# A change to a kernel

A Trainium2 kernel in raw Bass. Each change is traced through the code before it is run; then its result is given, and at the end why.

## The inputs

From the reference program:

~~~python
kernel_name = 'mk_seq_postln_d1_jaxref_r4_1a40e1'
_drawn_inputs = setup_inputs
def setup_inputs(seed: int=0):
    np.random.seed(seed)
    _w = jnp.asarray
    def _L0_attn_setup():
        import jax, jax.numpy as jnp
        import numpy as np
        import math
        B, N, E, D = (4, 2048, 256, 64)
        key = jax.random.key(seed)
        kx, kq, kk, kv, ko = jax.random.split(key, 5)
        x = jax.random.normal(kx, (B, N, E), dtype=jnp.float32)
        wq = jnp.sign(jax.random.normal(kq, (D, E), dtype=jnp.float32)) / math.sqrt(E)
        wk = jnp.sign(jax.random.normal(kk, (D, E), dtype=jnp.float32)) / math.sqrt(E)
        wv = jnp.sign(jax.random.normal(kv, (D, E), dtype=jnp.float32)) / math.sqrt(E)
        wo = jnp.sign(jax.random.normal(ko, (E, D), dtype=jnp.float32)) / math.sqrt(D)
        return {'x': x, 'wq': wq, 'wk': wk, 'wv': wv, 'wo': wo}
    _L0_attn_in = _L0_attn_setup()
    def _L0_ffn_setup():
        import jax, jax.numpy as jnp
        import numpy as np
        D_IN, D_HID = (256, 1024)
        def _ternary(key, shape):
            return jax.random.randint(key, shape, -1, 2).astype(jnp.float32)
        def _tlin(x, w, s):
            return jnp.einsum('bsi,oi->bso', x, w) * s
        key = jax.random.key(seed)
        ks = jax.random.split(key, 12)
        inv = lambda fan: 1.0 / np.sqrt(fan).astype(np.float32)
        return {'x': jax.random.normal(ks[0], (4, 512, D_IN), dtype=jnp.float32), 'w1_w': _ternary(ks[1], (D_HID, D_IN)), 'w1_s': jax.random.uniform(ks[2], (D_HID,), dtype=jnp.float32) * inv(D_IN), 'w2_w': _ternary(ks[3], (D_HID, D_IN)), 'w2_s': jax.random.uniform(ks[4], (D_HID,), dtype=jnp.float32) * inv(D_IN), 'h1_w': _ternary(ks[5], (D_HID, D_HID)), 'h1_s': jax.random.uniform(ks[6], (D_HID,), dtype=jnp.float32) * inv(D_HID), 'h2_w': _ternary(ks[7], (D_HID, D_HID)), 'h2_s': jax.random.uniform(ks[8], (D_HID,), dtype=jnp.float32) * inv(D_HID), 'w3_w': _ternary(ks[9], (D_IN, D_HID)), 'w3_s': jax.random.uniform(ks[10], (D_IN,), dtype=jnp.float32) * inv(D_HID)}
    _L0_ffn_in = _L0_ffn_setup()
    _d = {'L0_attn_x': _L0_attn_in['x'], 'L0_attn_wq': _L0_attn_in['wq'], 'L0_attn_wk': _L0_attn_in['wk'], 'L0_attn_wv': _L0_attn_in['wv'], 'L0_attn_wo': _L0_attn_in['wo'], 'L0_ffn_w1_w': _L0_ffn_in['w1_w'], 'L0_ffn_w1_s': _L0_ffn_in['w1_s'], 'L0_ffn_w2_w': _L0_ffn_in['w2_w'], 'L0_ffn_w2_s': _L0_ffn_in['w2_s'], 'L0_ffn_h1_w': _L0_ffn_in['h1_w'], 'L0_ffn_h1_s': _L0_ffn_in['h1_s'], 'L0_ffn_h2_w': _L0_ffn_in['h2_w'], 'L0_ffn_h2_s': _L0_ffn_in['h2_s'], 'L0_ffn_w3_w': _L0_ffn_in['w3_w'], 'L0_ffn_w3_s': _L0_ffn_in['w3_s']}
    _x0 = _d['L0_attn_x']
    _d['L0_attn_x'] = jax.random.normal(jax.random.fold_in(jax.random.key(seed), 1), (1, 4096, 256), dtype=_x0.dtype)
    del _x0
    return _d
def setup_inputs(seed=0):
    import zlib
    import numpy as np
    out = dict(_drawn_inputs(seed))
    spreads = {}
    factors = {'L0_ffn_w1_w': 8.0,
     'L0_ffn_w1_s': 8.0,
     'L0_ffn_w2_w': 8.0,
     'L0_ffn_w2_s': 8.0,
     'L0_ffn_h1_w': 8.0,
     'L0_ffn_h1_s': 8.0,
     'L0_ffn_h2_w': 8.0,
     'L0_ffn_h2_s': 8.0,
     'L0_ffn_w3_w': 8.0,
     'L0_ffn_w3_s': 8.0}
    for name, (base, spread) in spreads.items():
        noise = np.random.default_rng([zlib.crc32(name.encode()), seed]).standard_normal(out[name].shape)
        drawn = base * np.exp(spread * noise) if base else spread * noise
        out[name] = jnp.asarray(drawn.astype(out[name].dtype))
    for name, factor in factors.items():
        out[name] = (out[name] * factor).astype(out[name].dtype)
    return out
~~~

## The kernel

This version passes the check below. Parts that the changes do not touch are left out, as marked.

~~~python
import math
import concourse.bass as bass
from concourse import mybir
from contextlib import ExitStack
P = 128
TOK, E, D, HID = 4096, 256, 64, 1024
BLK = 512
NB = TOK // BLK
NP = NB // 2
TPB = BLK // P
EC = E // P
HC = HID // P
HALF = HID // 2
KH = HC // 2
EPS = 1e-5
CTX_SCALE = math.sqrt(3.0 / D)
NCST = 3
WCH = 1024
W1_AT, W2_AT = 0, EC * HID
NPROD = 7
USES = 18
# ... lines 22 to 29 stand in the diff
    return sum(2 if kind == "sums" else 1 for kind, _ in BIT_ORDER[:upto])
# ... lines 31 to 37 stand in the diff
def homes(p, l):
    a, b, c, d, e, f = quarters(p)
    return (a, b, c, d, e, f) if l == 0 else (f, e, b, a, c, d)
def slot_of(p, u):
    return (u - 2 if p == NP - 1 and u >= 16 else u) % SLOTS
def operand_home(p, u):
    if u < 2 * NPROD:
        x11, x21, x12, x22, t2, _ = homes(p, u // NPROD)
        return (x11, x21, t2, x11, x21, x12, x22)[u % NPROD]
    x11, x21, _, _, t2, c11 = homes(p, 1)
    return (c11, t2, x11, x21)[u - 2 * NPROD]
def build(nc, xT_in, xr_in, wkv_src, wq_in, wo_in, w1_in, w2_in, h1_in, h2_in, w3_src, sc_in, s3_in, out):
    f32, f32r, i32, u16 = mybir.dt.float32, mybir.dt.float32r, mybir.dt.int32, mybir.dt.uint16
    ALU, ACT, AX = mybir.AluOpType, mybir.ActivationFunctionType, mybir.AxisListType
    ctx = ExitStack()
    with ctx:
        def sem(name):
            return ctx.enter_context(nc.semaphore(name))
# ... lines 56 to 58 left out
        def sb(name, shape, dt=f32):
            at = top[0]
            top[0] = at + -(-math.prod(shape[1:]) * width[dt] // 32) * 32
            assert top[0] <= nc.sbuf_usable_end
            return nc.alloc_sbuf_tensor_at(name, shape, dt, offset=at)
        def over(name, at, shape, dt=f32):
            return nc.alloc_sbuf_tensor_at(name, shape, dt, offset=at)
        w12 = sb("w12", [P, 2 * EC * HID], f32r)
        w3_at = top[0]
        w3 = sb("w3", [P, HC, E], f32r)
        ring = sb("ring", [P, SLOTS, KH, HALF], f32r)
        q_at = top[0]
# ... lines 71 to 73 left out
        r_at = top[0]
        R = [sb(f"R{i}", [P, 2, KH, BLK], f32r) for i in range(SLOTS)]
        xr = sb("xr", [P, 4, TPB * E])
        x1T_at = top[0]
        x1T = [sb(f"x1T{i}", [P, 2, EC, BLK], f32r) for i in range(2)]
        qs_at = top[0]
        qs = [sb(f"qs{i}", [P, BLK], f32r) for i in range(2)]
        sg_at = top[0]
# ... lines 82 to 88 stand in the diff
        ones = sb("ones", [P, 1])
        nhalf = sb("nhalf", [P, TPB])
        eps = sb("eps", [P, TPB])
        nones = sb("nones", [P, TPB])
        shift = sb("shift", [P, 2, TPB])
        st = [sb(f"st{i}", [P, 2, TPB, 6]) for i in range(2)]
        mv = [sb(f"mv{i}", [P, 2, TPB, 2]) for i in range(2)]
# ... lines 96 to 110 stand in the diff
        unit = [over(f"unit{i}", unit_at[i], [P, 4, HALF]) for i in range(NU)]
        beside = [over(f"beside{i}", beside_at[i], [P, HALF]) for i in range(NU)]
        scaled = U[:, 1, 2:4, :].rearrange("p a n -> p (a n)").rearrange("p (t e) -> p t e", e=E)
        ps = ctx.enter_context(nc.psum_tensor("ps", [P, 8, BLK], f32))
        A, B = 0, 4
        w12_dram = nc.dram_tensor("w12_dram", (P, 2 * EC * HID), f32, kind="Internal").ap()
        q_dram = nc.dram_tensor("q_dram", (P, NB - 4, BLK), f32, kind="Internal").ap()
        w3_dram = nc.dram_tensor("w3_dram", (P, HC * E), f32, kind="Internal").ap()
        combos = nc.dram_tensor("combos", (P, 2, NPROD, KH, HALF), f32, kind="Internal").ap()
        combo_of = (5, 6, 0, 4, 3, 1, 2)
# ... lines 121 to 126 stand in the diff
        w3_relayed, w3_in = sem("w3_relayed"), sem("w3_in")
        unit_in = [sem(f"unit_in{i}") for i in range(NU)]
        unit_out = [sem(f"unit_out{i}") for i in range(NU)]
# ... lines 130 to 132 left out
        combo_step, combos_made, bits_done = sem("combo_step"), sem("combos_made"), sem("bits_done")
        flagsum, fsum_done, flag_done = sem("flagsum"), sem("fsum_done"), sem("flag_done")
        kv_ready, kv_out = sem("kv_ready"), sem("kv_out")
        et_ready, et_out = sem("et_ready"), sem("et_out")
        t1_ready, t1_hi, t1_lo = sem("t1_ready"), sem("t1_hi"), sem("t1_lo")
        q_ready, qhi_done, qlo_done = sem("q_ready"), sem("qhi_done"), sem("qlo_done")
        op_tile, op_ready, tr_ready = sem("op_tile"), sem("op_ready"), sem("tr_ready")
# ... lines 140 to 154 left out
        tile_sum = [sem(f"tile_sum{i}") for i in range(2)]
# ... lines 156 to 179 left out
        def rows_bank(b):
            if b < NB - 2:
                return A + 2 * (b % 2)
            return B + 2 * (b % 2)
        def rows_of(b):
            at = rows_bank(b)
# ... lines 186 to 196 stand in the diff
            sources = (h1_in, h2_in)
            def load_xT(f):
                sp.dma_start(xT[f][:, :], xT_in[:, f * TPB * E:(f + 1) * TPB * E]).then_inc(xT_here[f], 16)
            def store_q(b):
                sp.wait_ge(q_raw, b - 1)
                sp.dma_start(q_dram[:, b - 4, :], q_stage[b - 4][:, :]).then_inc(q_stored, 16)
            def load_q(b):
                sp.wait_ge(q_stored, 16 * (NB - 4))
                sp.dma_start(xr[:, b % 4, 0:BLK], q_dram[:, b - 4, :]).then_inc(xf_in[b % 4], 16)
            def load_rows(b):
                sp.dma_start(xr[:, b % 4, :], xr_in[:, b * TPB * E:(b + 1) * TPB * E]).then_inc(xf_in[b % 4], 16)
            def relay_w12(i):
                at = i * EC * HID
                sp.dma_start(w12_dram[:, at:at + EC * HID], (w1_in, w2_in)[i]).then_inc(w12_relayed[i], 16)
            def load_w12(i):
                at = i * EC * HID
                sp.wait_ge(w12_relayed[i], 16)
                sp.dma_start(w12[:, at:at + EC * HID].bitcast(f32), w12_dram[:, at:at + EC * HID]).then_inc(w12_in[i], 16)
# ... lines 215 to 223 left out
            def store_unit(i):
                sp.wait_ge(combos_made, i + 1)
                sp.dma_start(combos[:, i // KH, 0:4, i % KH, :], unit[i][:, :, :]).then_inc(unit_out[i], 16)
                sp.dma_start(combos[:, i // KH, 4, i % KH, :], beside[i][:, :]).then_inc(unit_out[i], 16)
            def load_ring(g):
                L, n = g // NPROD, g % NPROD
                if g >= SLOTS:
                    sp.wait_ge(prod, n_prod((g - SLOTS) // NPROD, (g - SLOTS) % NPROD, KH - 1))
                if L < 2 and n == 0:
                    sp.wait_ge(hidden_relayed[L], 32)
                if L < 2 and n == 2:
                    for i in range(L * KH, (L + 1) * KH):
                        sp.wait_ge(unit_out[i], UNIT_STORED)
                sp.dma_start(ring[:, g % SLOTS, :, :].bitcast(f32), combos[:, L % 2, combo_of[n], :, :]).then_inc(ring_in[g % SLOTS], 16)
            def store_block(b):
                if b == NB - 2:
                    sp.wait_ge(tail_norm, TPB)
                else:
                    sp.wait_ge(norm_done[1], b + 1)
                sp.dma_start(out[:, b * TPB * E:(b + 1) * TPB * E], xr[:, b % 4, :]).then_inc(stored[b % 2], 16)
# ... lines 244 to 250 stand in the diff
                sp.dma_start(dst, src).then_inc(cst_in, 16)
            relay_w12(0)
# ... lines 253 to 315 left out
            for q in range(TPB):
                sp.wait_ge(*((tile_norm[1], q + 1) if q < TPB - 1 else (last_norm[1], 1)))
                at = (NB - 1) * TPB * E + q * E
                sp.dma_start(out[:, at:at + E], xr[:, 3, q * E:(q + 1) * E]).then_inc(stored[1], 16)
            sp.wait_ge(stored[0], NP * 16)
            sp.wait_ge(stored[1], (NP - 1 + TPB) * 16)
        @block.gpsimd
        def _(pool):
# ... lines 324 to 329 left out
            nc.gpsimd.memset(eps[:, :], EPS).then_inc(made, 1)
            nc.gpsimd.memset(nones[:, :], -1.0).then_inc(made, 1)
# ... lines 332 to 338 stand in the diff
                    pool.wait_ge(op_ready, 1)
                if i >= 6:
                    pool.wait_ge(h_made, 2 * HC)
                nc.gpsimd.tensor_tensor(beside[i][:, :], w11, w21, ALU.subtract).then_inc(combo_step, 1)
                pool.wait_ge(combo_step, 3 * i + 1)
# ... lines 344 to 354 stand in the diff
                nc.gpsimd.tensor_tensor(ve[ln][:, k, :], mv[ln][:, k, :, 1], eps[:, :], ALU.add).then_inc(ve_done[ln], 1)
                pool.wait_ge(ve_done[ln], n)
                nc.gpsimd.tensor_tensor(rstd[ln][:, k, :], ve[ln][:, k, :], nhalf[:, :], ALU.pow).then_inc(rstd_done[ln], 1)
            def lo_of_last(c):
# ... lines 359 to 361 left out
                nc.gpsimd.tensor_tensor(r[:, 1, c, :], quarter[operand_home(p, u)][:, c, :], r[:, 0, c, :].bitcast(f32),
                                        ALU.subtract).then_inc(lo_tail, 1)
            def shift_of_block():
# ... lines 365 to 367 left out
                pool.wait_ge(rstd_done[1], NB - 1)
# ... lines 369 to 373 left out
            def inverse_deviation_tilewise(ln):
                for q in range(TPB):
                    pool.wait_ge(tile_aggr[ln], q + 1)
                    nc.gpsimd.tensor_tensor(ve[ln][:, ln, q:q + 1], mv[ln][:, ln, q, 1:2], eps[:, 0:1], ALU.add).then_inc(tile_ve[ln], 1)
                    pool.wait_ge(tile_ve[ln], q + 1)
                    nc.gpsimd.tensor_tensor(rstd[ln][:, ln, q:q + 1], ve[ln][:, ln, q:q + 1], nhalf[:, 0:1], ALU.pow).then_inc(tile_rstd[ln], 1)
                    if q < ACT_TILES[ln]:
                        shift_of_tile(ln, q)
# ... lines 382 to 386 left out
            def differences(p, l):
                L = 2 * p + l
                x11, _, x12, x22, t2 = (quarter[i] for i in homes(p, l)[:5])
                for c in range(KH):
# ... lines 391 to 399 left out
                    else:
                        pool.wait_ge(unit_out[0], UNIT_STORED)
                        pool.wait_ge(bits_done, n_bits("sums", 0))
                    nc.gpsimd.tensor_tensor(t2[:, c, :], x22[:, c, :], x12[:, c, :], ALU.subtract).then_inc(t_done, 1)
            def further_differences(p, l):
                L, u0 = 2 * p + l, NPROD * l
                x11, x21, _, _, t2 = (quarter[i] for i in homes(p, l)[:5])
                for c in range(KH):
                    pool.wait_ge(lo_done, n_split(p, u0, c))
                    pool.wait_ge(t_done, n_t(L, 2 * c + 1))
                    nc.gpsimd.tensor_tensor(x11[:, c, :], t2[:, c, :], x11[:, c, :], ALU.subtract).then_inc(t_done, 1)
                for c in range(KH):
# ... lines 412 to 420 stand in the diff
            combine(3)
            for p in range(NP):
# ... lines 423 to 443 left out
        def _(act):
            taken = [0]
            def bits(src, s, col):
                if taken[0]:
                    act.wait_ge(bits_done, taken[0])
                taken[0] += 1
# ... lines 450 to 455 stand in the diff
            def bits_of_whole(i):
                act.wait_ge(unit_in[i], 16)
                bits(unit[i][:, 0:3:2, :].bitcast(u16).rearrange("p a (n two) -> p a n two", two=2)[:, :, :, 0], 1 + i // KH, 3 * (i % KH))
            def bits_of_sums(i, parts=range(2)):
                act.wait_ge(combos_made, i + 1)
                if 0 in parts:
                    bits(low_halves(unit[i][:, :, :].rearrange("p a n -> p (a n)")), 1 + i // KH, 3 * (i % KH) + 1)
                if 1 in parts:
                    bits(low_halves(beside[i][:, :]), 1 + i // KH, 3 * (i % KH) + 2)
# ... lines 465 to 467 left out
            def raw_q(b):
                act.wait_ge(q_ready, b + 1)
                nc.scalar.copy(xr[:, b, 0:BLK] if b < 4 else q_stage[b - 4][:, :], ps[:, Q_BANK[b], :]).then_inc(q_raw, 1)
# ... lines 471 to 517 left out
            def hi(p, u, c):
# ... lines 519 to 523 left out
                elif u < NPROD:
                    beta, at = {0: (2 * p, 0), 1: (2 * p, KH), 6: (2 * p + 1, KH)}[n]
# ... lines 526 to 572 left out
            def hidden(p, l):
# ... lines 574 to 619 left out
                for j in range(KH):
                    gelu(p, l, 3, j)
                    if l == 0:
                        hi(p, u0 + 8, j)
# ... lines 624 to 672 stand in the diff
                if p < NP - 1:
                    beta = 2 * p + 2
                    for j in range(HC):
                        silu(beta, j, B)
# ... lines 677 to 690 left out
        def _(dve):
            def flag_out(s):
                dve.wait_ge(flagsum, s + 1)
                nc.vector.tensor_reduce(fsum[:, s:s + 1], flag_at(s), AX.X, ALU.max).then_inc(fsum_done, 1)
                dve.wait_ge(fsum_done, s + 1)
                nc.vector.tensor_scalar(flag[:, s:s + 1], fsum[:, s:s + 1], 0.0, None, ALU.is_gt).then_inc(flag_done, 1)
            def lo_of_q(b):
                lower = slice(D, 2 * D)
# ... lines 699 to 704 stand in the diff
                    nc.vector.tensor_tensor(x1T[b % 2][:, 1, c, :], ps[:, bank + c, :], x1T[b % 2][:, 0, c, :].bitcast(f32),
                                            ALU.subtract).then_inc(trlo_done, 1)
            def residual1(b, bank):
                dve.wait_ge(op_ready, b)
                dve.wait_ge(xf_in[b % 4], xf_rows(b))
                nc.vector.tensor_tensor(xr[:, b % 4, :], ps[:, bank:bank + 2, :].rearrange("p a n -> p (a n)"),
# ... lines 711 to 721 left out
            def stats(ln, b, n, tiles=range(TPB)):
# ... lines 723 to 729 left out
                for q in tiles:
                    last = nc.vector.bn_stats(st[ln][:, b % 2, q, :], y[:, q, :])
# ... lines 732 to 735 left out
                for q in range(TPB):
                    last = nc.vector.bn_aggr(mv[ln][:, b % 2, q, :], st[ln][:, b % 2, q, :])
                last.then_inc(aggr_done[ln], 1)
            def normalise(ln, b, n):
                y = xr[:, b % 4, :].rearrange("p (t e) -> p t e", e=E)
                dve.wait_ge(rstd_done[ln], n)
                for q in range(TPB):
                    last = nc.vector.tensor_scalar(y[:, q, :], y[:, q, :], mv[ln][:, b % 2, q, 0:1], rstd[ln][:, b % 2, q:q + 1],
# ... lines 744 to 769 left out
            def hidden(p, l):
# ... lines 771 to 801 left out
                for j in range(KH + 1):
                    if j < KH:
                        add_fourth(L, j)
                    if L == 0 and j == 1:
                        residual1(a, B)
                    if L == 0 and j == KH - 1:
                        residual1(b, B + 2)
                    if j > 0:
                        lo(p, u0 + 7, j - 1)
                if l == 0 and p > 0 and more:
# ... lines 812 to 820 stand in the diff
                if l == 1 and not more:
                    residual2(NB - 2)
# ... lines 823 to 835 left out
            for f in range(NB):
                dve.wait_ge(kv_ready, f + 1)
# ... lines 838 to 849 stand in the diff
            def normalised_tilewise(ln, b, add):
                y = xr[:, b % 4, :].rearrange("p (t e) -> p t e", e=E)
                for q in range(TPB):
                    add(q, y[:, q, :]).then_inc(tile_sum[ln], 1)
                    dve.wait_ge(tile_sum[ln], q + 1)
# ... lines 855 to 857 left out
                for q in range(ACT_TILES[ln], TPB):
                    dve.wait_ge(tile_rstd[ln], q + 1)
                    nc.vector.tensor_scalar(y[:, q, :], y[:, q, :], mv[ln][:, ln, q, 0:1], rstd[ln][:, ln, q:q + 1],
                                            ALU.subtract, ALU.mult).then_inc(last_norm[ln], 1)
            def attention_residual(q, y):
                dve.wait_ge(op_tile, q + 1)
                return nc.vector.tensor_tensor(y, ps[:, q, 0:E], y, ALU.add)
            def down_residual(q, y):
                dve.wait_ge(w3b, NP - 1 + q + 1)
                nc.vector.tensor_tensor(scaled[:, q, :], tail_rows(q), s3b[:, :], ALU.mult).then_inc(tile_scaled, 1)
                dve.wait_ge(tile_scaled, q + 1)
                return nc.vector.tensor_tensor(y, scaled[:, q, :], y, ALU.add)
            dve.wait_ge(xf_in[0], xf_rows(0))
            normalised_tilewise(0, 0, attention_residual)
            lo_of_transposed(0, 6)
            residual1(1, 4)
            dve.wait_ge(cst_in, 16 * NCST)
            for j in range(HC):
                gate(0, 0, j, A)
# ... lines 877 to 884 left out
            for j in range(HC):
                if j == KH:
                    dve.wait_ge(q_stored, 16 * (NB - 4))
                gate(0, 1, j, A)
                if j == 0:
                    lo(0, 0, KH - 1)
# ... lines 891 to 897 stand in the diff
                if p < NP - 1:
                    beta = 2 * p + 2
                    for j in range(HC):
                        gate(p + 1, beta, j, B)
# ... lines 902 to 911 left out
                    for c in range(KH):
                        lo(p + 1, 1, c)
# ... lines 914 to 931 stand in the diff
                    pe.wait_ge(x_first, 16)
                else:
                    pe.wait_ge(xT_here[f], 16)
                if f >= 2:
                    pe.wait_ge(kv_out, f - 1)
                xt = xT[f].rearrange("p (t c n) -> p t c n", c=EC, t=TPB)
                for q in range(TPB):
                    if f == 0 and q == 1:
                        pe.wait_ge(xT_here[0], 16)
                    for c in range(EC):
                        last = nc.tensor.matmul(ps[:, f % 2, q * P:(q + 1) * P], xt[:, q, c, :], wkv[:, c, :],
                                                start=c == 0, stop=c == EC - 1)
                last.then_inc(kv_ready, 1)
            def energy(f):
                pe.wait_ge(kv_out, f + 1)
                for q in range(TPB):
                    k, v = kv[f % 2][:, q * P:q * P + D], kv[f % 2][:, q * P + D:(q + 1) * P]
                    last = nc.tensor.matmul(ps[0:D, 2, 0:D], v, k, start=(f == 0 and q == 0),
                                            stop=(f == NB - 1 and q == TPB - 1))
                last.then_inc(et_ready, 1)
# ... lines 952 to 954 left out
            def attention_tile(b, q, to):
                for part in range(2):
                    if b == 0 and q == 0:
                        pe.wait_ge((t1_hi, t1_lo)[part], 1)
                    last = nc.tensor.matmul(to, qs[b % 2][:, q * P:(q + 1) * P], T1s[:, part, :], start=part == 0, stop=part == 1)
                return last
            def attention_out(b, to):
                pe.wait_ge(qlo_done, b + 1)
                for q in range(TPB):
                    last = attention_tile(b, q, to(q))
                last.then_inc(op_ready, 1)
            def transposed_tile(b, q, bank):
                y = xr[:, b % 4, :].rearrange("p (t e) -> p t e", e=E)
                for c in range(EC):
                    last = nc.tensor.transpose(ps[:, bank + c, q * P:(q + 1) * P], y[:, q, c * P:(c + 1) * P], ident[:, :])
                return last
            def transposes(b, bank):
                pe.wait_ge(norm_done[0], b)
                for q in range(TPB):
# ... lines 974 to 983 stand in the diff
            def exact(ap):
                return ap
            def plain(ap):
                return ap.bitcast(f32)
            def stages_from(s, stages):
                if s == len(stages):
                    return
                load_flag(s)
                with pe.If(inexact[s] == 0):
                    stages[s](exact)
                    stages_from(s + 1, stages)
                with pe.Else():
                    for n in range(s, len(stages)):
                        pe.wait_ge(flag_done, n + 1)
                        stages[n](plain)
# ... lines 999 to 1009 left out
            def l1(beta, base, view, side=None):
                for t in range(2 * HC):
                    j, at = t // 2, (W1_AT, W2_AT)[t % 2]
# ... lines 1013 to 1015 left out
                    for n in range(2 * EC):
                        c, part = (n % EC, n // EC) if t == 0 else (n // 2, n % 2)
# ... lines 1018 to 1020 left out
                        last = nc.tensor.matmul(ps[:, base + t % 4, :], w, view(x1T[beta % 2][:, part, c, :]),
# ... lines 1022 to 1025 left out
            def bank_free(p, l, n, j):
# ... lines 1027 to 1047 left out
                elif n == 5:
                    pe.wait_ge(add_done, n_add(L, 0, j))
                    if p < NP - 1 and l == 1 and j == 0:
                        pe.wait_ge(trlo_done, EC * (2 * p + 4))
                else:
                    pe.wait_ge(add_done, n_add(L, 1, j))
            def product(p, l, n, view):
                L, u = 2 * p + l, NPROD * l + n
                g = NPROD * L + n
                bank = B if n in (0, 2, 3, 4) else A
# ... lines 1058 to 1064 stand in the diff
                    for k in range(KH):
                        if j == 0:
                            pe.wait_ge(lo_done, n_split(p, u, k))
                        w = view(ring[:, g % SLOTS, k, j * P:(j + 1) * P])
                        for part in range(2):
                            last = nc.tensor.matmul(ps[:, bank + j, :], w, view(R[slot_of(p, u)][:, part, k, :]),
                                                    start=n in (0, 1, 5) and k == 0 and part == 0,
                                                    stop=n in (1, 4, 6) and k == KH - 1 and part == 1, skip_group_check=True)
                    last.then_inc(prod, 1)
            def hidden(p, l, view):
                L = 2 * p + l
                more = p < NP - 1
                a, b = 2 * p + 2, 2 * p + 3
                for n in range(4):
                    product(p, l, n, view)
                if more and l == 1:
                    for i in range(2):
                        pe.wait_ge(add_done, n_add(L, 0, 2 * i + 1))
                        transposes(a + i, A + 2 * i)
                product(p, l, 4, view)
                product(p, l, 5, view)
                if l == 0 and more:
                    for i in range(2):
                        pe.wait_ge(gelu_done, n_gelu(L, 1, 2 * i + 1))
# ... lines 1089 to 1095 stand in the diff
                product(p, l, 6, view)
            def w3_half(b, half, view):
                p, u = b // 2, 14 + 2 * (b % 2) + half
                at = {14: 0, 15: KH, 16: KH, 17: 0}[u]
# ... lines 1100 to 1107 left out
                for k in range(KH):
                    pe.wait_ge(lo_done, n_split(p, u, k))
                    w = view(w3[:, at + k, :])
                    for q in range(TPB):
                        for part in range(2):
                            last = nc.tensor.matmul(rows_of(b)[:, q, :], view(slot[:, part, k, q * P:(q + 1) * P]), w,
# ... lines 1114 to 1121 left out
            def w3_last(view):
                p, L = NP - 1, 2 * NP - 1
                def tile(u, q):
                    first = u == 16
                    slot, at = R[slot_of(p, u)], KH if first else 0
                    if first:
                        pe.wait_ge(*((gelu_done, n_gelu(L, 1, 2 + q)) if q < 2 else (add_done, n_add(L, 2, q - 2))))
                    for k in range(KH):
                        if q == 0:
                            pe.wait_ge(*((lo_tail, k + 1) if first else (lo_done, n_split(p, 16, k))))
                        for part in range(2):
                            last = nc.tensor.matmul(tail_rows(q), view(slot[:, part, k, q * P:(q + 1) * P]), view(w3[:, at + k, :]),
                                                    start=first and k == 0 and part == 0, stop=not first and k == KH - 1 and part == 1,
                                                    skip_group_check=True)
                    if not first:
                        last.then_inc(w3b, 1)
                for u, q in ((16, 0), (16, 1), (16, 2), (17, 0), (16, 3), (17, 1), (17, 2), (17, 3)):
                    tile(u, q)
            pe.wait_ge(zeros_made, 1)
# ... lines 1141 to 1167 stand in the diff
            def attention_half(h):
                pe.wait_ge(qlo_done, 2)
                pe.wait_ge(q_raw, 4 + h)
# ... lines 1171 to 1189 stand in the diff
                        pe.wait_ge(trlo_done, EC)
                        transposes(1, 6)
# ... lines 1192 to 1202 stand in the diff
                        hidden(p, 0, view)
                        hidden(p, 1, view)
                    if p < NP - 1:
                        l1(2 * p + 2, B, view)
                        w3_half(2 * p, 0, view)
                        w3_half(2 * p, 1, view)
                        w3_half(2 * p + 1, 0, view)
                        l1(2 * p + 3, B, view)
# ... lines 1211 to 1217 stand in the diff
def kernel(**inputs):
    import numpy as np
# ... lines 1220 to 1245 left out
~~~

## The check

Each version is built for the chip and then run in the instruction-level simulator with its race detector on. The run must end, and the outputs must be finite and agree with the reference within bounds. A version can fail by a data race, a semaphore race, a deadlock, NaN or inf, wrong values, a read of memory that it has not written, or a refusal by the build. The simulator fills memory that was never written with NaN and refuses most reads of bytes that still belong to an earlier tile.

## Change 1, to the kernel above

~~~diff
--- before.py
+++ after.py
@@ -22,8 +22,8 @@
 SLOTS = 3
 NU = 2 * KH
 BITS = 3 * KH
-BIT_ORDER = [("whole", 0), *[("w12", i) for i in range(4)], ("whole", 1), ("sums", 0), ("sums", 1),
-             ("whole", 2), ("whole", 3), ("sums", 2), ("sums", 3), ("whole", 4), ("whole", 5), ("sums", 4),
+BIT_ORDER = [("wq", 0), ("whole", 0), *[("w12", i) for i in range(4)], ("whole", 1), ("whole", 2), ("sums", 0), ("whole", 3),
+             ("sums", 1), ("sums", 2), ("sums", 3), ("whole", 4), ("whole", 5), ("sums", 4),
              ("whole", 6), ("whole", 7), ("sums", 5), ("sums", 6), ("sums", 7), ("w3", 0), ("w3", 1)]
 def n_bits(what, i):
     upto = BIT_ORDER.index((what, i)) + 1
@@ -31,7 +31,8 @@
 WARM_START = 7
 TR1_AFTER = 4
 ACT_TILES = (2, 3)
-Q_BETWEEN = 5
+Q_BETWEEN = 4
+FLAGS = 5
 Q_BANK = (4, 5, 6, 7, 5, 4, 5, 3)
 def quarters(p):
     return (0, 1, 2, 3, 4, 5) if p % 2 == 0 else (1, 0, 3, 2, 5, 4)
@@ -82,7 +83,6 @@
         sg = sb("sg", [P, 2, BLK])
         junk = sb("junk", [P, 2 * WCH], mybir.dt.uint8)
         T1s = sb("T1s", [2 * D, 2, E], f32r)
-        wq = sb("wq", [P, EC, 2 * D])
         s3b = sb("s3b", [P, E])
         sc = sb("sc", [P, 4, HC])
         ident = sb("ident", [P, P])
@@ -96,15 +96,19 @@
         ve = [sb(f"ve{i}", [P, 2, TPB]) for i in range(2)]
         rstd = [sb(f"rstd{i}", [P, 2, TPB]) for i in range(2)]
         lowf = sb("lowf", [P, 4, BITS])
-        fsum = sb("fsum", [1, 4])
-        flag = sb("flag", [1, 4], i32)
+        fsum = sb("fsum", [1, FLAGS])
+        flag = sb("flag", [1, FLAGS], i32)
         kv = [over(f"kv{i}", q_at + 2048 * i, [P, BLK]) for i in range(2)]
         wkv = over("wkv", q_at + 4096, [P, EC, 2 * D])
         wo = over("wo", q_at + 5120, [D, E])
         ET = over("ET", q_at + 6144, [D, 2, D])
         zeros = over("zeros", q_at + 8192, [P, BLK], mybir.dt.bfloat16)
         q_stage = [over(f"q_stage{i}", q_at + 3 * 8192 + 2048 * i, [P, BLK]) for i in range(NB - 4)]
+        wq = over("wq", q_at + 2 * 8192, [P, EC, 2 * D])
+        wqr = over("wqr", q_at + 2 * 8192 + 1024, [P, EC, 2 * D], f32r)
         xT = [over(f"xT{f}", r_at + 4096 * f, [P, TPB * E]) for f in range(NB)]
+        xhi = [over(f"xhi{i}", x1T_at + 4096 * i, [P, EC, BLK], f32r) for i in range(4)]
+        xlo = [over(f"xlo{f}", r_at + 4096 * f, [P, TPB * E], f32r) for f in range(NB)]
         t2_at, c11_at = q_at + 4 * 8192, q_at + 5 * 8192
         unit_at = (t2_at, r_at + 2 * 16384, r_at + 2 * 16384 + 8192, u_at, u_at + 8192, w3_at, x1T_at, x1T_at + 8192)
         beside_at = (c11_at, c11_at + 2048, c11_at + 4096, c11_at + 6144, qs_at, qs_at + 2048, sg_at + 2048, sg_at)
@@ -121,6 +125,7 @@
         wkv_in, wq_here, cst_in, x_first = sem("wkv_in"), sem("wq_in"), sem("cst_in"), sem("x_first")
         xT_here = [sem(f"xT_in{f}") for f in range(NB)]
         q_raw, q_stored = sem("q_raw"), sem("q_stored")
+        wq_rounded, xhi_done, xlo_done = sem("wq_rounded"), sem("xhi_done"), sem("xlo_done")
         xf_in = [sem(f"xf_in{i}") for i in range(4)]
         w12_relayed = [sem(f"w12_relayed{i}") for i in range(2)]
         w12_in = [sem(f"w12_in{i}") for i in range(2)]
@@ -186,11 +191,13 @@
             return ps[:, at:at + 2, :].rearrange("p a n -> p (a n)").rearrange("p (t e) -> p t e", e=E)
         def tail_rows(q):
             return ps[:, (B + 2, B + 3, A, A + 1)[q], 0:E]
+        def tiles_of(x):
+            return x.rearrange("p (t c n) -> p c t n", c=EC, t=TPB)
         def low_halves(ap):
             return ap.bitcast(u16).rearrange("p (n two) -> p n two", two=2)[:, :, 0]
         def flag_at(s):
-            bank = (A + 3, B + 3, B + 3, B)[s]
-            return ps[0:1, bank, 0:(4 * BITS if s == 3 else BITS)]
+            bank = (A + 3, A + 3, B + 3, B + 3, B)[s]
+            return ps[0:1, bank, 0:(1, BITS, BITS, BITS, 4 * BITS)[s]]
         block = ctx.enter_context(nc.Block())
         @block.sync
         def _(sp):
@@ -244,7 +251,6 @@
             sp.dma_start(xT[0][:, 0:E], xT_in[:, 0:E]).then_inc(x_first, 16)
             sp.dma_start(xT[0][:, E:TPB * E], xT_in[:, E:TPB * E]).then_inc(xT_here[0], 16)
             load_xT(1)
-            sp.dma_start(wq[:, :, :], wq_in).then_inc(wq_here, 16)
             for f in range(2, NB):
                 load_xT(f)
             for dst, src in ((wo[:, :], wo_in), (sc[:, :, :], sc_in), (s3b[:, :], s3_in.partition_broadcast(P))):
@@ -332,7 +338,7 @@
             nc.gpsimd.memset(lowf[:, :, :], 0.0).then_inc(made, 1)
             pool.wait_ge(made, 7)
             def combine(i):
-                w11, w21, _, w22 = (unit[i][:, a, :] for a in range(4))
+                w11, w21, w12_, w22 = (unit[i][:, a, :] for a in range(4))
                 pool.wait_ge(unit_in[i], 16)
                 pool.wait_ge(bits_done, n_bits("whole", i))
                 if i in (4, 5):
@@ -344,11 +350,8 @@
                 nc.gpsimd.tensor_tensor(w21, w21, w22, ALU.add).then_inc(combo_step, 1)
                 pool.wait_ge(combo_step, 3 * i + 2)
                 nc.gpsimd.tensor_tensor(w11, w21, w11, ALU.subtract).then_inc(combo_step, 1)
-                if i != 1:
-                    last_sum(i)
-            def last_sum(i):
                 pool.wait_ge(combo_step, 3 * i + 3)
-                nc.gpsimd.tensor_tensor(unit[i][:, 2, :], unit[i][:, 2, :], unit[i][:, 0, :], ALU.subtract).then_inc(combos_made, 1)
+                nc.gpsimd.tensor_tensor(w12_, w12_, w11, ALU.subtract).then_inc(combos_made, 1)
             def inverse_deviation(ln, n):
                 k = (n - ln) % 2
                 pool.wait_ge(aggr_done[ln], n)
@@ -412,9 +415,8 @@
                     pool.wait_ge(lo_done, n_split(p, u0 + 1, c))
                     nc.gpsimd.tensor_tensor(x21[:, c, :], x21[:, c, :], t2[:, c, :], ALU.subtract).then_inc(t_done, 1)
             combine(0)
+            inverse_deviation_tilewise(0)
             combine(1)
-            inverse_deviation_tilewise(0)
-            last_sum(1)
             inverse_deviation(0, 1)
             pool.wait_ge(norm_done[0], 1)
             combine(2)
@@ -450,6 +452,15 @@
                 n = math.prod(src.shape[1:])
                 dst = junk[:, 0:n] if len(src.shape) == 2 else junk[:, 0:n].rearrange("p (a n) -> p a n", a=src.shape[1])
                 nc.scalar.activation(dst, src, ACT.Copy, accum_out=lowf[:, s, col:col + 1]).then_inc(bits_done, 1)
+            def bits_of_wq():
+                bits(low_halves(wq[:, :, :].rearrange("p c n -> p (c n)")), 0, BITS - 1)
+            def high_x(f):
+                act.wait_ge(xT_here[f], 16)
+                if f == 0:
+                    act.wait_ge(x_first, 16)
+                if f >= 4:
+                    act.wait_ge(q_ready, f - 3)
+                nc.scalar.copy(xhi[f % 4].rearrange("p c (t n) -> p c t n", t=TPB), tiles_of(xT[f])).then_inc(xhi_done, 1)
             def bits_of_w12(i):
                 act.wait_ge(w12_in[i // EC], 16)
                 bits(low_halves(w12[:, i * WCH:(i + 1) * WCH]), 0, i)
@@ -624,49 +635,61 @@
                     elif not more:
                         hi(p, u0 + 10, j)
             nc.scalar.dma_start(wkv[:, :, :], wkv_src).then_inc(wkv_in, 16)
+            nc.scalar.dma_start(wq[:, :, :], wq_in).then_inc(wq_here, 16)
             act.wait_ge(made, 7)
             nc.scalar.activation(rstd[1][:, 0, 0:1], ones[:, :], ACT.Silu)
+            act.wait_ge(wq_here, 16)
+            bits_of_wq()
+            nc.scalar.copy(wqr[:, :, :], wq[:, :, :]).then_inc(wq_rounded, 1)
+            for f in range(4):
+                high_x(f)
             hi_of_q(0)
+            high_x(4)
             hi_of_q(1)
+            high_x(5)
+            raw_q(2)
+            high_x(6)
+            raw_q(3)
+            high_x(7)
             bits_of_whole(0)
-            raw_q(2)
-            raw_q(3)
-            for i in range(4):
-                bits_of_w12(i)
-            raw_q(4)
-            bits_of_whole(1)
-            bits_of_sums(0, range(1))
+            bits_of_w12(0)
+            bits_of_w12(1)
             act.wait_ge(t1_ready, 1)
             nc.scalar.activation(T1s[:, 0, :], ps[:, 3, 0:E], ACT.Copy, scale=CTX_SCALE).then_inc(t1_hi, 1)
-            bits_of_sums(0, range(1, 2))
+            raw_q(4)
+            bits_of_w12(2)
+            bits_of_w12(3)
             raw_q(5)
             for q in range(ACT_TILES[0]):
                 normalise_tile(0, 0, q, q + 1, tile_norm[0])
+            bits_of_whole(1)
             raw_q(6)
             hi_of_transposed(0, 6)
             raw_q(7)
-            bits_of_sums(1)
             act.wait_ge(cst_in, 16 * NCST)
             for j in range(HC):
                 silu(0, j, A)
-                if j == 1:
+                if j == 0:
                     bits_of_whole(2)
-                if j == 3:
-                    bits_of_whole(3)
+                if j == 2:
+                    bits_of_sums(0)
                 if j == TR1_AFTER:
                     hi_of_transposed(1, 6)
                 if j >= KH:
                     hi(0, 0, j - KH)
+                if j == 6:
+                    bits_of_whole(3)
             for j in range(HC):
                 silu(1, j, A)
                 if j == 0:
-                    bits_of_sums(2)
+                    bits_of_sums(1)
                 if j < KH:
                     hi(0, 1, j)
-                if j == 4:
+                if j == 3:
+                    bits_of_sums(2)
+                if j == 5:
                     bits_of_sums(3)
-                if j == 6:
-                    bits_of_whole(4)
+            bits_of_whole(4)
             for p in range(NP):
                 hidden(p, 0)
                 hidden(p, 1)
@@ -699,6 +722,11 @@
                 raw = ps[lower, Q_BANK[b], :] if b < 2 else xr[lower, b % 4, 0:BLK]
                 dve.wait_ge(qhi_done, b + 1)
                 nc.vector.tensor_tensor(qs[b % 2][lower, :], raw, qs[b % 2][lower, :].bitcast(f32), ALU.subtract).then_inc(qlo_done, 1)
+            def low_x(f):
+                dve.wait_ge(kv_ready, f + 1)
+                dve.wait_ge(xhi_done, f + 1)
+                nc.vector.tensor_tensor(tiles_of(xlo[f]), tiles_of(xT[f]), xhi[f % 4].bitcast(f32).rearrange("p c (t n) -> p c t n", t=TPB),
+                                        ALU.subtract).then_inc(xlo_done, 1)
             def lo_of_transposed(b, bank):
                 for c in range(EC):
                     dve.wait_ge(trhi_done, b * EC + (c + 1))
@@ -812,9 +840,9 @@
                     residual1(a, B)
                     residual1(b, B + 2)
                 if L == 0:
-                    flag_out(2)
+                    flag_out(3)
                 if p == 0 and l == 1:
-                    flag_out(3)
+                    flag_out(4)
                 if l == 1 and not more:
                     for c in range(KH):
                         lo(p, u0 + 8, c)
@@ -838,12 +866,17 @@
                 if f >= 2:
                     dve.wait_ge(et_ready, f - 1)
                 nc.vector.tensor_copy(kv[f % 2][:, :], ps[:, f % 2, :]).then_inc(kv_out, 1)
+                if f < NB - 1:
+                    low_x(f)
+                if f == 0:
+                    flag_out(0)
                 if 1 <= f <= 2:
                     lo_of_q(f - 1)
-            flag_out(0)
+            flag_out(1)
             dve.wait_ge(et_ready, NB)
             nc.vector.tensor_copy(ET[:, :, :], ps[0:D, 2, 0:D].unsqueeze(1).broadcast_to([D, 2, D])).then_inc(et_out, 1)
             dve.wait_ge(t1_ready, 1)
+            low_x(NB - 1)
             dve.wait_ge(t1_hi, 1)
             nc.vector.scalar_tensor_tensor(T1s[:, 1, :], ps[:, 3, 0:E], CTX_SCALE, T1s[:, 0, :].bitcast(f32),
                                            ALU.mult, ALU.subtract).then_inc(t1_lo, 1)
@@ -891,7 +924,7 @@
                 elif j <= KH:
                     lo(0, 1, j - 1)
                 if j == 5:
-                    flag_out(1)
+                    flag_out(2)
             for p in range(NP):
                 hidden(p, 0)
                 hidden(p, 1)
@@ -914,18 +947,19 @@
             normalised_tilewise(1, NB - 1, down_residual)
         @block.tensor
         def _(pe):
-            q_taken = [0]
-            def q_pieces(n):
-                for _ in range(n):
-                    b, h, c = q_taken[0] // 4, q_taken[0] // 2 % 2, q_taken[0] % 2
-                    q_taken[0] += 1
-                    if h == 0 and c == 0:
+            def q_pieces(pieces, view):
+                for n in pieces:
+                    b, part, c = n // 4, n // 2 % 2, n % 2
+                    if part == 0 and c == 0:
+                        pe.wait_ge(xhi_done, b + 1)
                         if b >= 4:
                             pe.wait_ge(*((qlo_done, 2), (qlo_done, 1), (q_raw, 3), (tile_sum[0], TPB))[b - 4])
-                    xt = xT[b].rearrange("p (t c n) -> p t c n", c=EC, t=TPB)
-                    last = nc.tensor.matmul(ps[:, Q_BANK[b], h * 2 * P:(h + 1) * 2 * P], wq[:, c, :], xt[:, 2 * h:2 * h + 2, c, :],
-                                            start=c == 0, stop=c == EC - 1)
-                    if h == 1 and c == 1:
+                    if part == 1 and c == 0:
+                        pe.wait_ge(xlo_done, b + 1)
+                    x = xhi[b % 4][:, c, :] if part == 0 else tiles_of(xlo[b])[:, c, :, :]
+                    last = nc.tensor.matmul(ps[:, Q_BANK[b], :], wqr[:, c, :] if view is exact else wq[:, c, :], view(x),
+                                            start=part == 0 and c == 0, stop=part == 1 and c == 1)
+                    if part == 1 and c == 1:
                         last.then_inc(q_ready, 1)
             def kv_products(f):
                 if f == 0:
@@ -974,10 +1008,15 @@
                     last = transposed_tile(b, q, bank)
                 last.then_inc(tr_ready, 1)
             def flag_sum(s):
-                pe.wait_ge(bits_done, (n_bits("w12", 3), n_bits("sums", KH - 1), n_bits("sums", NU - 1), n_bits("w3", 1))[s])
-                at = lowf[:, :, :].rearrange("p s c -> p (s c)") if s == 3 else lowf[:, s, :]
+                pe.wait_ge(bits_done, (n_bits("wq", 0), n_bits("w12", 3), n_bits("sums", KH - 1), n_bits("sums", NU - 1), n_bits("w3", 1))[s])
+                if s == 0:
+                    at = lowf[:, 0, BITS - 1:BITS]
+                elif s < FLAGS - 1:
+                    at = lowf[:, s - 1, :]
+                else:
+                    at = lowf[:, :, :].rearrange("p s c -> p (s c)")
                 nc.tensor.matmul(flag_at(s), ones[:, :], at, start=True, stop=True).then_inc(flagsum, 1)
-            inexact = [None] * 4
+            inexact = [None] * FLAGS
             def load_flag(s):
                 pe.wait_ge(flag_done, s + 1)
                 inexact[s] = pe.value_load(flag[0:1, s:s + 1], min_val=0, max_val=1)
@@ -1058,7 +1097,7 @@
                 for j in range(KH):
                     if L == 0 and n == 6 and j == KH - 1:
                         pe.wait_ge(sum_done[0], 3)
-                        flag_sum(2)
+                        flag_sum(3)
                     bank_free(p, l, n, j)
                     if j == 0:
                         pe.wait_ge(ring_in[g % SLOTS], 16 * (g // SLOTS + 1))
@@ -1089,7 +1128,7 @@
                         attention_out(a + i, lambda q, at=B + 2 * i: ps[:, at + q // 2, q % 2 * E:(q % 2 + 1) * E])
                 if p == 0 and l == 1:
                     pe.wait_ge(gelu_done, n_gelu(L, 1, 0))
-                    flag_sum(3)
+                    flag_sum(4)
                 if not more and l == 1:
                     w3_half(NB - 2, 0, view)
                     w3_half(NB - 2, 1, view)
@@ -1141,27 +1180,32 @@
             keep_clock(WARM_START, 3)
             pe.wait_ge(wkv_in, 16)
             kv_products(0)
-            for f in range(1, NB):
-                kv_products(f)
-                if f == 1:
-                    pe.wait_ge(wq_here, 16)
-                if f == NB - 1:
-                    flag_sum(0)
-                energy(f - 1)
-                if f <= Q_BETWEEN:
-                    q_pieces(4)
-            energy(NB - 1)
-            pe.wait_ge(cst_in, 16 * NCST)
-            q_pieces(1)
-            pe.wait_ge(et_out, 1)
-            pe.wait_ge(fsum_done, 1)
-            nc.tensor.matmul(ps[:, 3, 0:E], ET[:, :, :].rearrange("p a d -> p (a d)"), wo[:, :],
-                             start=True, stop=True).then_inc(t1_ready, 1)
-            q_pieces(3)
             pe.wait_ge(made, 7)
-            pe.wait_ge(qlo_done, 1)
-            for q in range(TPB):
-                attention_tile(0, q, ps[:, q, 0:E]).then_inc(op_tile, 1)
+            flag_sum(0)
+            kv_products(1)
+            energy(0)
+            def front(view):
+                pe.wait_ge(wq_rounded, 1)
+                q_pieces(range(4), view)
+                for f in range(2, NB):
+                    kv_products(f)
+                    if f == NB - 1:
+                        flag_sum(1)
+                    energy(f - 1)
+                    if f <= Q_BETWEEN:
+                        q_pieces(range(4 * (f - 1), 4 * f), view)
+                energy(NB - 1)
+                pe.wait_ge(cst_in, 16 * NCST)
+                q_pieces(range(16, 18), view)
+                pe.wait_ge(et_out, 1)
+                pe.wait_ge(fsum_done, 2)
+                nc.tensor.matmul(ps[:, 3, 0:E], ET[:, :, :].rearrange("p a d -> p (a d)"), wo[:, :],
+                                 start=True, stop=True).then_inc(t1_ready, 1)
+                q_pieces(range(18, 23), view)
+                pe.wait_ge(qlo_done, 1)
+                for q in range(TPB):
+                    attention_tile(0, q, ps[:, q, 0:E]).then_inc(op_tile, 1)
+                q_pieces(range(23, 28), view)
             def transposed_first(q):
                 pe.wait_ge(*((tile_norm[0], q + 1) if q < ACT_TILES[0] else (last_norm[0], q - ACT_TILES[0] + 1)))
                 return transposed_tile(0, q, 6)
@@ -1171,19 +1215,15 @@
                 for q in (2 * h, 2 * h + 1):
                     last = attention_tile(1, q, ps[:, 4 + h, q % 2 * E:(q % 2 + 1) * E])
                 return last
-            taken_by_branch = q_taken[0]
             def first_l1(view):
-                q_taken[0] = taken_by_branch
-                q_pieces(3)
                 pe.wait_ge(q_raw, 2)
                 transposed_first(0)
-                q_pieces(2)
+                q_pieces(range(28, 30), view)
                 transposed_first(1)
-                q_pieces(2)
+                q_pieces(range(30, 32), view)
                 transposed_first(2)
                 attention_half(0)
                 transposed_first(3).then_inc(tr_ready, 1)
-                q_pieces(1)
                 attention_half(1).then_inc(op_ready, 1)
                 def side(t):
                     if t == 2 * TR1_AFTER + 1:
@@ -1192,11 +1232,11 @@
                 def flag_side(t):
                     if t == HC + 4:
                         pe.wait_ge(trlo_done, 2 * EC)
-                        flag_sum(1)
+                        flag_sum(2)
                 l1(0, A, view, side)
                 l1(1, A, view, flag_side)
-            stages_from(0, (first_l1, lambda view: hidden(0, 0, view), lambda view: hidden(0, 1, view)))
-            load_flag(3)
+            stages_from(0, (front, first_l1, lambda view: hidden(0, 0, view), lambda view: hidden(0, 1, view)))
+            load_flag(FLAGS - 1)
             def rest(view):
                 for p in range(NP):
                     if p > 0:
@@ -1211,7 +1251,7 @@
                         w3_half(2 * p + 1, 1, view)
                     else:
                         w3_last(view)
-            with pe.If(inexact[3] == 0):
+            with pe.If(inexact[FLAGS - 1] == 0):
                 rest(exact)
             with pe.Else():
                 rest(plain)
~~~

### Trace

1. Hunks in order.
 - BIT_ORDER gains ("wq", 0) and is reordered. Q_BETWEEN becomes 4, FLAGS is 5.
 - wq moves to q_at+16384 (1024 bytes), with wqr at q_at+17408. xhi lies over x1T (4 x 4096 bytes), xlo over xT. fsum and flag grow to 5.
 - New semaphores: wq_rounded, xhi_done, xlo_done. flag_at has five entries, with banks 3, 3, 7, 7, 4.
 - SP loses the wq load and ACT's queue gains it. Pool's combine regains its last sum inline, and the inverse_deviation_tilewise call moves ahead of combine(1).
 - ACT gets bits_of_wq, high_x and a reordered prologue. DVE gets low_x and shifted flag numbers.
 - PE's q_pieces takes a list of pieces and a view. flag_sum has five stages, and the front part becomes a stage in a branch.

2. xhi over x1T: is the space large enough, and is it free? x1T is 2 x (2·2·512·4) = 16384 bytes, and four xhi of 4096 fill exactly that. The first x1T write comes from hi_of_transposed(0, 6). The transposes it reads end with `transposed_first(3).then_inc(tr_ready, 1)`, issued after `q_pieces(range(30, 32), view)`. The Trainium skill's TensorE page says matmuls start and complete in program order, so all xhi reads are over by then. The body of hi_of_transposed is left out, so its exact wait is unseen.

3. Reuse of xhi[f % 4]: high_x(4) waits `q_ready, f - 3` = 1, which is the end of block 0. Block 0's part 1 waited for `xlo_done, b + 1`, so low_x(0) has also read xhi[0]. high_x(7) waits q_ready 4, the end of block 3. Closed by these two waits.

4. xlo written in place over xT: low_x(f) waits kv_ready f+1 (PE has read xT[f]) and xhi_done f+1 (ACT has read it). Input and output have the same element positions. R[0] and R[1] overwrite the area in hi(0, 0, ·) and hi(0, 1, ·), behind silu(0, j) at j = 4 and behind silu(1, j); their matmuls follow piece 31 on PE. Free by then.

5. wq in quarter 2: homes(0, 0) makes quarter 2 x12, written by gate(0, 1, j) for j below 4, after l1(1) and hence after every q piece. wq is loaded by DMA with wq_here 16, and ACT waits for that before bits_of_wq and before writing wqr. PE waits wq_rounded 1. Every byte has a writer before its first reader.

6. Bank 3: warm-up, flag_sum(0), flag_sum(1), T1, attention tile 3, then q block 7. flag_sum(1) follows load_flag(0), which waits flag_done 1, so DVE has read the first flag. T1 waits fsum_done 2. Block 7 waits tile_sum[0] 4. No overlap among these accesses.

7. Does the ACT order of bits match BIT_ORDER? ACT issues wq, whole 0, w12 0 and 1, then w12 2 and 3, whole 1, whole 2, sums 0, whole 3, sums 1, sums 2, sums 3, whole 4. BIT_ORDER has the same order. The counts are wq 1, whole 0 = 2, w12 0..3 = 3, 4, 5, 6, whole 1 = 7.

8. First trips of the front.
 - PE: kv_products(0), then flag_sum(0) waiting bits_done 1. ACT supplies that from bits_of_wq after made 7 and wq_here.
 - DVE f=0: kv copy, low_x(0) on xhi_done 1, then flag_out(0) gives flag_done 1.
 - PE: kv_products(1), energy(0) on kv_out 1, load_flag(0), then pieces 0..3 on xhi 1 and xlo 1, giving q_ready 1.
 - f=2: kv_products(2), energy(1) on kv_out 2, pieces 4..7 on xlo 2. DVE f=1 must finish low_x(1), which precedes its lo_of_q(0). q_ready 2 follows and releases hi_of_q(1).
 - f=3 and 4: blocks 2 and 3 likewise, to q_ready 4. ACT passes raw_q(2), raw_q(3) and high_x(7).
 These trips move.

9. Last trip, f = 7: kv_products(7), then `if f == NB - 1: flag_sum(1)`. Its wait is the second entry of the tuple, n_bits("w12", 3) = 6. Can ACT reach 6? After high_x(7), ACT issues `bits_of_whole(0)`, `bits_of_w12(0)`, `bits_of_w12(1)`, which brings bits_done to 1+1+2 = 4. The next line is `act.wait_ge(t1_ready, 1)`, and `bits_of_w12(2)` and `bits_of_w12(3)` stand below it, after the T1s copy and raw_q(4).

10. Who gives t1_ready? Only the PE matmul into `ps[:, 3, 0:E]` with `.then_inc(t1_ready, 1)`. In front it comes after the whole f loop, energy(7), pieces 16 and 17, et_out and `fsum_done, 2`. It is behind flag_sum(1) in PE's program. PE waits for bits_done 6 and ACT holds it at 4 while waiting for t1_ready.

11. Could anything else raise bits_done? The printed increment is in `bits`, called on ACT only, one per call. bits_of_w12 makes one call over 1024 columns. Before the change all four w12 calls stood above the t1_ready wait. DVE cannot help either: flag_out(1) waits flagsum 2, which the same blocked PE must give, and fsum_done 2 lies behind that. Both branches of the If run the same front, so the view does not matter.

12. Remaining places, briefly. raw_q(4) below t1_ready is consistent, since block 6 waits q_raw 3 only after T1. Pool's inverse_deviation_tilewise before combine(1) waits on tile_aggr, which needs the attention tiles, so it sits behind the same stop. The operands are legal: SBUF f32r moving operands of 512 columns into one bank, and ACT and DVE elementwise work in SBUF.

13. The cycle in steps 9 and 10 is certain on every schedule and is met before any output is produced. No race or unwritten read was found ahead of it. The forecast is that PE, ACT and then DVE stop for ever in the front stage.

Verdict before the run: it deadlocks (chance of passing: 3 in 100).

### Result

The version deadlocked.

~~~text
DeadlockException: Deadlock detected!
simulate(): machine quiescent with 55 timeline(s) still parked — deadlock:
  core 0 I-1015: parked on SemWait { wait: SyncWait { sync_type: semaphore, id: 160, ant_name: Some("t1_ready"), wait_mode: sem_ge_imm, wait_value: Some(1), wait_reg: None }, receive_overhead_ns: 8 }
  core 0 I-168: parked on SemWait { wait: SyncWait { sync_type: semaphore, id: 112, ant_name: Some("q_raw"), wait_mode: sem_ge_imm, wait_value: Some(3), wait_reg: None }, receive_overhead_ns: 0 }
  core 0 I-3003: parked on SemWait { wait: SyncWait { sync_type: semaphore, id: 153, ant_name: Some("flagsum"), wait_mode: sem_ge_imm, wait_value: Some(2), wait_reg: None }, receive_overhead_ns: 7 }
  core 0 I-401: parked on SemWait { wait: SyncWait { sync_type: semaphore, id: 208, ant_name: Some("tile_aggr0"), wait_mode: sem_ge_imm, wait_value: Some(1), wait_reg: None }, receive_overhead_ns: 35 }
[cut]
~~~

## Trying a fix

Steps 9 and 10 found this. `t1_ready` 1 is ACT's wait and `flagsum` 2 is DVE's in `flag_out(1)`; `q_raw` 3 is likely SP's. PE's line is cut. The repair supplies `bits_done` 6 before `t1_ready`, so the last two w12 calls move up.

~~~diff
--- before.py
+++ after.py
@@ -655,9 +655,9 @@
             bits_of_w12(0)
             bits_of_w12(1)
+            bits_of_w12(2)
+            bits_of_w12(3)
             act.wait_ge(t1_ready, 1)
             nc.scalar.activation(T1s[:, 0, :], ps[:, 3, 0:E], ACT.Copy, scale=CTX_SCALE).then_inc(t1_hi, 1)
             raw_q(4)
-            bits_of_w12(2)
-            bits_of_w12(3)
             raw_q(5)
             for q in range(ACT_TILES[0]):
~~~

ACT now reaches `bits_done` 6 before it waits for T1, so `flag_sum(1)`, `flag_out(1)` and `t1_ready` follow. The bit order and counts stay the same. SP's left-out w12 loads must not wait for `q_raw` 3; the passing version also took all four w12 counts before `raw_q(4)`, so they do not. The remaining risk is a later fault in the new front or flag stages that the stop hid; the printed waits there close. Chance of passing: 85 in 100.

The patched version passed the check.

The run confirms that all four w12 counts before the `t1_ready` wait cure the fault; the patched version was not run on a chip. Every hunk of the change remains, except that the T1s copy and `raw_q(4)` again follow `bits_of_w12(2)` and `bits_of_w12(3)`, so that part of the reordering is taken back. `flag_sum(1)` could move below T1 on PE instead, with `flag_out(1)`, the `fsum_done` wait and the bank changed to suit. SP's calls of `load_w12` stand in left-out lines; the forecast inferred from ACT's order in the passing version that they do not wait for `q_raw` 3.

## Why change 1 failed

The rule comes from the code: ACT and PE may not each wait for an increment that stands later in the other's program. Before the change all four w12 calls stood above ACT's `t1_ready` wait, which protected `flag_sum` ahead of T1 on PE.

A chip would hang too (not run): the Trainium skill's hang page lists unsatisfiable semaphore waits as a cause.

The trace in hindsight. Steps 9 and 10 decided it, and they hold. Step 11 foresaw DVE's stop and step 12 Pool's. The order in step 7 and the 16384 bytes in step 2 hold as well. Step 2 said that the body of `hi_of_transposed` is left out, so its claim on x1T rests partly on an unseen wait. Step 5 puts `gate(0, 1, j)` after `l1(1)`, which is too late: `l1` cycles through four banks, so the gates run while `l1(1)` is under way. Its conclusion stands, because all of `l1(1)` follows the last q piece on PE. The patched version leaves these overlays and the bit order as the change made them, and it passes, which supports steps 2 to 7 for the simulator only.

To carry over. When a change reorders one engine's calls around a wait, recount the semaphore value reached before that wait, and compare it with every value another engine needs before it can signal that wait.
